# A change to a kernel

A Trainium2 kernel in raw Bass. Each change is traced through the code before it is run; then its result is given, and at the end why.

## The inputs

The reference program's inputs, by name, type and shape:

~~~text
x: float32 [4, 512, 128]
ctx_512: float32 [4, 77, 64]
g_xattn: float32 [4]
g_ffn: float32 [4]
L0_xattn_Wq: float32 [128, 128]
L0_xattn_bq: float32 [128]
L0_xattn_Wk: float32 [64, 128]
L0_xattn_bk: float32 [128]
L0_xattn_Wv: float32 [64, 128]
L0_xattn_bv: float32 [128]
L0_xattn_Wo: float32 [128, 128]
L0_xattn_bo: float32 [128]
L0_ffn_w1: float32 [512, 128]
L0_ffn_b1: float32 [512]
L0_ffn_w2: float32 [128, 512]
L0_ffn_b2: float32 [128]
L0_ffn_gamma: float32 [128]
L0_ffn_beta: float32 [128]
L1_xattn_ln1_g: float32 [128]
L1_xattn_ln1_b: float32 [128]
L1_xattn_ln2_g: float32 [128]
L1_xattn_ln2_b: float32 [128]
L1_xattn_a1_wq: float32 [16, 128, 32]
L1_xattn_a1_wk: float32 [16, 128, 32]
L1_xattn_a1_wv: float32 [16, 128, 32]
L1_xattn_a1_li1_w: float32 [512, 128]
L1_xattn_a1_li1_b: float32 [128]
L1_xattn_a1_lnx_g: float32 [128]
L1_xattn_a1_lnx_b: float32 [128]
L1_xattn_a1_lny_g: float32 [128]
L1_xattn_a1_lny_b: float32 [128]
L1_xattn_a1_ln3_g: float32 [128]
L1_xattn_a1_ln3_b: float32 [128]
L1_xattn_a1_li2_w: float32 [128, 512]
L1_xattn_a1_li2_b: float32 [512]
L1_xattn_a1_li3_w: float32 [512, 128]
L1_xattn_a1_li3_b: float32 [128]
L1_xattn_a2_wq: float32 [16, 128, 32]
L1_xattn_a2_wk: float32 [16, 64, 32]
L1_xattn_a2_wv: float32 [16, 64, 32]
L1_xattn_a2_li1_w: float32 [512, 128]
L1_xattn_a2_li1_b: float32 [128]
L1_xattn_a2_lnx_g: float32 [128]
L1_xattn_a2_lnx_b: float32 [128]
L1_xattn_a2_lny_g: float32 [64]
L1_xattn_a2_lny_b: float32 [64]
L1_xattn_a2_ln3_g: float32 [128]
L1_xattn_a2_ln3_b: float32 [128]
L1_xattn_a2_li2_w: float32 [128, 512]
L1_xattn_a2_li2_b: float32 [512]
L1_xattn_a2_li3_w: float32 [512, 128]
L1_xattn_a2_li3_b: float32 [128]
L1_ffn_Wq: float32 [16, 8, 128]
L1_ffn_bq: float32 [16, 8]
L1_ffn_Wk: float32 [16, 8, 128]
L1_ffn_bk: float32 [16, 8]
L1_ffn_Wv: float32 [16, 8, 128]
L1_ffn_bv: float32 [16, 8]
L1_ffn_We: float32 [8, 128, 128]
L1_ffn_be: float32 [8, 128]
L1_ffn_Wsw: float32 [8, 128]
L1_ffn_bsw: float32 [8]
L1_ffn_gamma: float32 [128]
L1_ffn_beta: float32 [128]
L2_xattn_Wq: float32 [128, 128]
L2_xattn_bq: float32 [128]
L2_xattn_Wk: float32 [64, 128]
L2_xattn_bk: float32 [128]
L2_xattn_Wv: float32 [64, 128]
L2_xattn_bv: float32 [128]
L2_ffn_rW1: float32 [128, 256]
L2_ffn_rb1: float32 [256]
L2_ffn_rW2: float32 [256, 4]
L2_ffn_rb2: float32 [4]
L2_ffn_We1: float32 [4, 128, 512]
L2_ffn_be1: float32 [4, 512]
L2_ffn_We2: float32 [4, 512, 128]
L2_ffn_be2: float32 [4, 128]
L3_xattn_Wq: float32 [128, 128]
L3_xattn_Wkv: float32 [256, 64]
L3_xattn_Wo: float32 [128, 128]
L3_ffn_Wqkv: float32 [384, 128]
L3_ffn_bqkv: float32 [384]
L3_ffn_Wo: float32 [128, 128]
L3_ffn_bo: float32 [128]
L3_ffn_g1: float32 [128]
L3_ffn_be1: float32 [128]
L3_ffn_g2: float32 [128]
L3_ffn_be2: float32 [128]
L3_ffn_Wg: float32 [8, 128]
L3_ffn_W1: float32 [8, 128, 512]
L3_ffn_b1: float32 [8, 512]
L3_ffn_W2: float32 [8, 512, 128]
L3_ffn_b2: float32 [8, 128]
~~~

## The kernel

This version passes the check below. Parts that the changes do not touch are left out, as marked.

~~~python
from contextlib import ExitStack
import concourse.bass as bass
import numpy as np
from concourse import mybir
F32 = mybir.dt.float32
BF16 = mybir.dt.bfloat16
ALU = mybir.AluOpType
ACT = mybir.ActivationFunctionType
AX = mybir.AxisListType
B, S, D = 4, 512, 128
C, KC = 64, 77
HEADS = 16
# ... lines 13 to 89 left out
def program(nc, xT, ctxT, const, packs, l2w, w1, w2, out, tables):
    ctx = ExitStack()
    with ctx:
# ... lines 93 to 96 left out
        ps = ctx.enter_context(nc.psum_tensor("ps", [128, 8, 512], F32))
# ... lines 98 to 100 left out
        def scb(i):
            return PSB[2 + i]
        def aux(u):
            return PSB[6 + u]
        ncst = sum(n for _, n in CONST)
# ... lines 106 to 112 left out
        for g, items in GROUPS.items():
            wt[g] = sb("w_" + g, [128, sum(c for _, _, c in items)])
# ... lines 115 to 119 left out
        identb = sb("identb", [128, 128], BF16)
        w1q = sb("w1q", [128, 512], BF16)
# ... lines 122 to 176 left out
        VECTOR = Steps(sem("vector_steps"), tables[2])
# ... lines 178 to 202 left out
        def rbank(x):
            return scb(x % 3)
# ... lines 205 to 344 left out
        def _(sp):
# ... lines 346 to 377 left out
                first_matrix(k)
            sp.wait_ge(answered, 16 * TILES)
            for n in range(B):
                sp.dma_start(big[:, n, :].rearrange("p (t d) -> p t d", t=4),
                             answers[512 * n:512 * n + 512, :].rearrange("(t p) d -> p t d", p=128))\
                    .then_inc(gathered[n], 16)
            for n in range(B):
                sp.wait_ge(*VECTOR["out", n])
                sp.dma_start(out[:, 512 * n:512 * n + 512], x_of(n)).then_inc(stored, 16)
            sp.wait_ge(stored, 16 * B)
        @block.gpsimd
        def _(pool):
            def turn(n):
                pool.wait_ge(turn_ended, 4 * n)
                pool.sem_inc(clearing, 1)
                for steps in ALL:
                    pool.sem_clear(steps.sem)
                pool.sem_clear(l2_loaded)
                pool.sem_inc(turn_begins, 1)
            def keep():
                for n in range(32):
                    j = ktile_of(n)
                    diag = prob(n)[:, :, 128 * j:128 * j + 128]
                    pool.wait_ge(*TENSOR["a1", "den", n])
                    pool.affine_select(diag, diag, pattern=[[0, 4], [-1, 128]], compare_op=ALU.is_gt, fill=0.0,
                                       base=0, channel_multiplier=1).then_inc(*POOL.did("a1", "mask", n))
            def columns_of_ones():
                pool.wait_ge(*TENSOR["a1", "AV", 31])
                for u in U:
                    own = vt[:] if u == 0 else vt1
                    for h in (0, 1):
                        ins = pool.tensor_copy(own[:, :, 256 * h:256 * h + 256],
                                               K["col8"][:, 256 - 256 * h:512 - 256 * h].unsqueeze(1).to_broadcast([128, 4, 256]))
                    ins.then_inc(*POOL.did("l1f", "ones", u))
            def keep_past():
                for n in range(32):
                    j = n % 4
                    diag = prob(n)[:, :, 128 * j:128 * j + 128]
                    pool.wait_ge(*SCALAR["l1f", "exp", n, 3])
                    pool.affine_select(diag, diag, pattern=[[0, 4], [1, 128]], compare_op=ALU.is_ge, fill=0.0,
                                       base=0, channel_multiplier=-1).then_inc(*POOL.did("l1f", "mask", n))
            def ones_beside(tag, free):
                for u in U:
                    if free:
                        pool.wait_ge(*TENSOR[free, u])
                    for h in (0, 1):
                        ins = pool.tensor_copy(vx[:, u, 256 * h:256 * h + 256], K["col8"][0:KC, 256 - 256 * h:512 - 256 * h])
                    ins.then_inc(*POOL.did(tag, "ones", u))
            turn(1)
            with pool.Fori(0, TURNS) as t:
                ones_beside("l0x", None)
                keep()
                columns_of_ones()
                keep_past()
                ones_beside("l3x", "l2x y")
                turn(t + 2)
                POOL.n = 0
            pool.memset(shares, 0.0).then_inc(*POOL.did("l3f zeros"))
            for i in range(B):
                pool.wait_ge(*VECTOR["l3f qkv", "q", i])
                pool.wait_ge(*VECTOR["l3f qkv", "k", 3])
                if i >= 2:
                    pool.wait_ge(*TENSOR["l3f S", i - 2])
                for j in (2, 3):
                    ins = pool.tensor_tensor(prods(i, j), qT[:, 0, i, :], keyed(j), ALU.mult)
                ins.then_inc(*POOL.did("l3f prod", i))
            pool.wait_ge(*TENSOR["l3f S", 3])
            for k in (3, 5, 15):
                ins = pool.memset(table(k), 0.0)
            ins.then_inc(*POOL.did("moe zeros"))
            pool.wait_ge(filled, 32)
            for i in range(16):
                pool.wait_ge(*VECTOR["moe where"])
                pool.wait_ge(*SCALAR["moe tokens", i // 4] if i < 15 else SCALAR["moe token tile"])
                pool.indirect_dma_start(by_expert, bass.IndirectOffsetOnAxis(ap=where[:, i:i + 1], axis=0), tokens(i),
                                        None).then_inc(scattered, 16)
            for k in range(TILES):
                pool.wait_ge(*VECTOR["moe answer", k])
                pool.indirect_dma_start(answers, bass.IndirectOffsetOnAxis(ap=token_of(k), axis=0), answer(k), None)\
                    .then_inc(answered, 16)
# ... lines 458 to 463 stand in the diff
                    pe.matmul(lin(u), K["centre"], src(u), start=True, stop=True).then_inc(*TENSOR.did(tag, "c", u))
# ... lines 465 to 470 stand in the diff
                    if h and h[0] == "R":
                        pe.wait_ge(*VECTOR[tag, "max", h[1], h[2]])
                    elif h and h[0] == "turned":
                        pe.wait_ge(*SCALAR[tag, "shift", h[1]])
                    elif h:
                        pe.wait_ge(*SCALAR[tag, "exp", h[1], h[2]])
                def rowscores(u, a):
                    i, hf = a // 2, a % 2
                    x = cplace("R", u, a)
                    free(x)
                    if a == 0:
                        pe.wait_ge(*VECTOR[tag, "kv", u])
                        pe.wait_ge(*VECTOR[tag, "q", u])
                    for b in (0, 1):
                        c = 2 * hf + b
                        at = slice(32 * c, 32 * c + 32)
                        if dh == 8:
                            mm = pe.matmul(PSB[cbank(x) + b][:, 0:4 * KC], qT[at, u, 0, 128 * i:128 * i + 128],
                                           kt[at, u].rearrange("p k t -> p (k t)"), start=True, stop=True,
                                           tile_position=(32 * c, 0))
                        else:
                            mm = pe.matmul(PSB[cbank(x) + b][:, 0:4 * KC], qT[:, u, c, 128 * i:128 * i + 128],
                                           apart(u)[:, c], start=True, stop=True)
                    mm.then_inc(*TENSOR.did(tag, "R", u, a))
                def turned(u):
                    x = cplace("turned", u)
                    pe.wait_ge(*VECTOR[tag, "cut", u])
                    free(x)
                    for i in range(4):
                        mm = pe.transpose(PSB[cbank(x)].bitcast(BF16)[:, 128 * i:128 * i + 128],
                                          cut[:, i].rearrange("p c r -> p (c r)"), identb[:])
                    mm.then_inc(*TENSOR.did(tag, "turned", u))
                def colscores(u, a):
                    k, hf = a // 2, a % 2
                    x = cplace("T", u, a)
                    free(x)
                    if a == 0:
                        pe.wait_ge(*SCALAR[tag, "shift", u])
                    for less in (False, True):
                        for b in (0, 1):
                            c = 2 * hf + b
                            at = slice(32 * c, 32 * c + 32)
                            keys = minus[at, k:k + 1].to_broadcast([32, KC]) if less else kt[at, u, k, :]
                            query = shift[at, u, :] if less else qT[at, u, 0 if dh == 8 else k, :]
                            mm = pe.matmul(PSB[cbank(x) + b][0:KC, :], keys, query, start=not less, stop=less,
                                           tile_position=(32 * c, 0))
                    mm.then_inc(*TENSOR.did(tag, "T", u, a))
                def sums(u, k):
                    if dh == 8:
                        return
                    pe.wait_ge(*SCALAR[tag, "exp", u, 2 * k + 1])
                    if u and k == 0:
                        pe.wait_ge(*SCALAR[tag, "den", 0])
                    for c in range(4):
                        mm = pe.matmul(PSB[1][32 * c:32 * c + 32, :],
                                       K["col8"][0:KC, 128 * k + 32 * c:128 * k + 32 * c + 32], cprob(u, k)[:, c, :],
                                       start=k == 0, stop=k == 3, tile_position=(0, 32 * c), skip_group_check=True)
                    mm.then_inc(*TENSOR.did(tag, "den", u, k))
                def values(u, k):
                    if dh == 8:
                        pe.wait_ge(*SCALAR[tag, "exp", u, 2 * k + 1])
                        if u and k % 2 == 0:
                            pe.wait_ge(*SCALAR[tag, "kept", 0, k // 2])
                    elif u or k:
                        pe.wait_ge(*SCALAR[tag, "o", u if k else 0, (k - 1) % 4])
                    for c in range(4):
                        at = 128 * k + 32 * c
                        mm = pe.matmul(PSB[k // 2 if dh == 8 else 0][32 * c:32 * c + 32, :], vx[:, u, at:at + 32],
                                       cprob(u, k)[:, c, :], start=dh == 32 or k % 2 == 0, stop=dh == 32 or k % 2 == 1,
                                       tile_position=(0, 32 * c), skip_group_check=True)
                    mm.then_inc(*TENSOR.did(tag, "AV", u, k))
                def heads(u, hf):
                    x = 34 + u
                    if hf == 0:
                        free_late(x)
                    pe.wait_ge(*SCALAR[tag, "kept", u, hf])
                    to = PSB[cbank(x)][:, 0:64].rearrange("p (i c k) -> p i c k", i=4, c=4)
                    source = (xn if hf == 0 else sq)[:, u, :]
                    for i in range(4):
                        mm = pe.matmul(to[:, i, :, 2 * hf:2 * hf + 2], source[:, 128 * i:128 * i + 128],
# ... lines 551 to 601 left out
            def attend():
# ... lines 603 to 616 left out
                def turned(Q):
# ... lines 618 to 620 left out
                    for i in range(4):
                        mm = pe.transpose(rbank(x).bitcast(BF16)[:, 128 * i:128 * i + 128],
                                          cut[:, i].rearrange("p c r -> p (c r)"), identb[:])
# ... lines 624 to 689 left out
            def attend_past(token_values, logits):
# ... lines 691 to 704 left out
                def diagonals(p, h):
                    x, lo = pplace(p, h), 128 * ktile_past(p)
                    for b in (0, 1):
                        mm = pe.matmul(PSB[pbank(x) + b][:, lo:lo + 128], identb[:], beyond[:], start=False, stop=True)
                    mm.then_inc(*TENSOR.did("l1f", "R", p, h))
                def turned(Q):
# ... lines 711 to 714 left out
                    for i in range(4):
                        mm = pe.transpose(PSB[pbank(x)].bitcast(BF16)[:, 128 * i:128 * i + 128],
                                          cut[:, i].rearrange("p c r -> p (c r)"), identb[:])
# ... lines 718 to 752 left out
                def heads(u, hf):
                    bank = 3 - 2 * u
                    pe.wait_ge(*(VECTOR["l1f", "raised", 7] if u == 0 else VECTOR["l1f", "later", 0]))
                    pe.wait_ge(*SCALAR["l1f", "kept", 2 * u + hf])
                    to = PSB[bank][:, 0:64].rearrange("p (i c k) -> p i c k", i=4, c=4)
# ... lines 758 to 761 left out
                def spread_out(tag, u, bank):
                    pe.wait_ge(*VECTOR["l1f", tag, u])
                    for i in range(4):
                        mm = pe.matmul(PSB[bank][:, 128 * i:128 * i + 128], xn[:, u, 128 * i:128 * i + 128], ident, start=True,
# ... lines 766 to 812 left out
            def chunks4(tag, w, src, ready, last_reader):
                for u in U:
                    for r in ready(u):
                        pe.wait_ge(*r)
                    for c in range(4):
                        if u:
                            pe.wait_ge(*last_reader(c))
                        pe.matmul(scb(c), w[:, 128 * c:128 * c + 128], src(u), start=True, stop=True)\
# ... lines 821 to 828 left out
            def context_kv(tag, wk, wv, src, dh):
                for u in U:
                    for g in range(4 if dh == 32 else 1):
                        pe.matmul(scb(2 * u)[:, KC * g:KC * g + KC], wk[:, 128 * g:128 * g + 128], src[:, u, :],
                                  start=True, stop=True)
                    nv = 512 if dh == 32 else 128
                    pe.matmul(scb(2 * u + 1)[0:KC, 0:nv], src[:, u, :], wv[:, 0:nv], start=True, stop=True)\
# ... lines 836 to 846 left out
            def experts(tag, E, W1, W2, src):
                def up(n):
                    e, u = n // 2, n % 2
                    for c in range(4):
                        if n:
                            pe.wait_ge(*SCALAR[tag + " act", (n - 1) // 2, (n - 1) % 2, c])
                        mm = pe.matmul(scb(c), W1(e)[:, 128 * c:128 * c + 128], src(u), start=True, stop=True)
# ... lines 854 to 888 left out
            with pe.Fori(0, TURNS) as t:
                pe.wait_ge(*VECTOR["begin", 1])
                context_kv("l0x", W["l0"]["Wk"], W["l0"]["Wv"], cs, 8)
                norm("l0x", lambda u: xs[:, u, :], lambda u: VECTOR["begin", u])
                linear("l0x q", W["l0"]["Wq"], lambda u: xn[:, u, :], lambda u: [VECTOR["l0x", "n", u]])
                cross("l0x", 8)
                linear("l0x y", W["l0"]["Wo"], lambda u: xn[:, u, :], lambda u: [VECTOR["l0x", "o", u]])
                for u in U:
                    pe.wait_ge(*VECTOR["l0x res", u])
# ... lines 898 to 900 left out
                for u in U:
                    pe.wait_ge(*VECTOR["l0f q1", u])
                    auxb = aux(u).bitcast(BF16)
                    for i in range(4):
                        mm = pe.transpose(auxb[:, 128 * i:128 * i + 128], tq(u)[:, 128 * i:128 * i + 128], identb[:])
                    mm.then_inc(*TENSOR.did("l0f q1T", u))
                for u in U:
                    pe.wait_ge(*VECTOR["l0f xq", u])
                    for i in range(4):
                        if u:
                            pe.wait_ge(*VECTOR["l0f h", 0, i])
                        pe.matmul(scb(i), xq(u)[:, 128 * i:128 * i + 128], w1q[:], start=True, stop=True)\
                            .then_inc(*TENSOR.did("l0f h", u, i))
                for u in U:
                    pe.wait_ge(*VECTOR["l0f q2", u])
                    for i in range(4):
                        if u:
                            pe.wait_ge(*SCALAR["l0f xq2", 0, i])
                        sbb = scb(i).bitcast(BF16)
                        for c in range(4):
                            mm = pe.transpose(sbb[:, 128 * c:128 * c + 128],
                                              tq2(u)[:, 512 * i + 128 * c:512 * i + 128 * c + 128], identb[:])
# ... lines 923 to 966 left out
                norm("l1c", lambda u: x1[:, u, :], lambda u: VECTOR["a1 x1", u])
                norm("l1d", lambda u: x1[:, u, :], lambda u: VECTOR["l1c x1", u])
# ... lines 969 to 999 left out
                def turned_hot(u):
                    pe.wait_ge(*VECTOR["l1f hot", u])
                    bank = (1, 2)[u]
                    if u:
                        pe.wait_ge(*VECTOR["l1f o", 1])
                    for i in range(4):
                        mm = pe.transpose(PSB[bank].bitcast(BF16)[0:E1, 128 * i:128 * i + 128], hot(u)[:, i, :], identb[:])
# ... lines 1007 to 1014 left out
                def chosen(n):
# ... lines 1016 to 1020 left out
                    pe.matmul(PSB[3 + n % 3], identb[0:E1, e:e + 1].to_broadcast([E1, 128]), hotT(u), start=True, stop=True)\
# ... lines 1022 to 1058 left out
                context_kv("l2x", w["Wk"], w["Wv"], cs, 8)
                norm("l2x", lambda u: xs[:, u, :], lambda u: VECTOR["l1f res", u])
                linear("l2x q", w["Wq"], lambda u: xn[:, u, :], lambda u: [VECTOR["l2x", "n", u]])
                for u in U:
                    pe.wait_ge(*VECTOR["l2x q", u])
                    pe.wait_ge(*VECTOR["l2x", "kv", 1])
                    for i in range(4):
                        mm = pe.matmul(scb(u)[:, KC * i:KC * i + KC], qT[:, u, 0, 128 * i:128 * i + 128],
                                       kt[:, u, 0, :], start=True, stop=True)
                    mm.then_inc(*TENSOR.did("l2x S", u))
                for u in U:
                    pe.wait_ge(*VECTOR["l2x nrm", u])
                    for i in range(4):
                        mm = pe.transpose(aux(u)[0:KC, 128 * i:128 * i + 128], pX(u)[:, 0, i, :], ident)
                    mm.then_inc(*TENSOR.did("l2x T", u))
                for u in U:
                    pe.wait_ge(*SCALAR["l2x ev", u])
                    pe.matmul(lin(u), vx[:, u, 0:128], sq[0:KC, u, :], start=True, stop=True)\
                        .then_inc(*TENSOR.did("l2x y", u))
                pe.transpose(scb(3)[0:E2, 0:128], w["be2"], ident).then_inc(*TENSOR.did("l2f b2"))
                norm("l2f", lambda u: xs[:, u, :], lambda u: VECTOR["l2x res", u])
                for u in U:
                    pe.wait_ge(*VECTOR["l2f", "n", u])
                    if u:
                        pe.wait_ge(*VECTOR["l2f b2"])
                    for c in range(2):
                        mm = pe.matmul(scb(2 * u + c), w["rW1"][:, 128 * c:128 * c + 128], xn[:, u, :], start=True,
                                       stop=True)
                    mm.then_inc(*TENSOR.did("l2f r", u))
                for u in U:
                    pe.wait_ge(*SCALAR["l2f r", u])
# ... lines 1090 to 1093 left out
                    mm.then_inc(*TENSOR.did("l2f logits", u))
                pe.wait_ge(l2_loaded, 16)
                def up(n):
                    e, u = n // 2, n % 2
                    for c in range(4):
                        if n:
                            pe.wait_ge(*SCALAR["l2f act", n - 1, c])
                        pe.matmul(scb(c), l2e[:, 512 * e + 128 * c:512 * e + 128 * c + 128], xn[:, u, :], start=True,
                                  stop=True).then_inc(*TENSOR.did("l2f up", n, c))
                def down(n):
                    e, u = n // 2, n % 2
                    pe.wait_ge(*SCALAR["l2f act", n, 3])
                    if e:
                        pe.wait_ge(*VECTOR["l2f out", n - 2])
# ... lines 1108 to 1112 left out
                    mm.then_inc(*TENSOR.did("l2f down", n))
                up(0)
                for n in range(2 * E2):
# ... lines 1116 to 1118 left out
                    if n == 2:
                        cw_turn("l2f", E2)
                for u in U:
                    pe.wait_ge(*VECTOR["l2f cwT", u])
                    pe.wait_ge(*VECTOR["l2f out", 2 * E2 - 2 + u])
# ... lines 1124 to 1128 left out
                    mm.then_inc(*TENSOR.did("l2f sum", u))
                w = W["l3"]
                pe.wait_ge(loaded["l3"], 16)
                context_kv("l3x", w["Wk"], w["Wv"], cs, 8)
                norm("l3x", lambda u: xs[:, u, :], lambda u: VECTOR["l2f res", u])
                linear("l3x q", w["Wq"], lambda u: xn[:, u, :], lambda u: [VECTOR["l3x", "n", u]])
                cross("l3x", 8)
                linear("l3x y", w["Wo"], lambda u: xn[:, u, :], lambda u: [VECTOR["l3x", "o", u]])
# ... lines 1137 to 1293 left out
        def _(act):
# ... lines 1295 to 1393 left out
            def mlp(tag, b2):
                gelu_set()
                for u in U:
                    for c in range(4):
                        act.wait_ge(*TENSOR[tag + " h", u, c])
                        A(hid[u][:, c, :], scb(c), ACT.Gelu, bias=b2[:, c:c + 1])\
                            .then_inc(*SCALAR.did(tag + " gelu", u, c))
                exp_set()
            def experts(tag, E, b1, func):
                for n in range(2 * E):
# ... lines 1404 to 1406 left out
                    for c in range(4):
                        act.wait_ge(*TENSOR[tag + " up", e, u, c])
                        A(hid[u][:, c, :], scb(c), func, bias=b1[:, 4 * e + c:4 * e + c + 1])\
# ... lines 1410 to 1432 left out
            with act.Fori(0, TURNS) as t:
                exp_set()
                norm("l0x")
                cross("l0x", 8)
# ... lines 1437 to 1443 left out
                for u in U:
                    for i in range(4):
                        act.wait_ge(*TENSOR["l0f q2T", u, i])
                        A(xq2(u)[:, :, 128 * i:128 * i + 128],
                          scb(i).bitcast(BF16)[:, 0:512].rearrange("p (c s) -> p c s", c=4), ACT.Identity)\
# ... lines 1449 to 1464 left out
                norm("l1c")
# ... lines 1466 to 1492 left out
                norm("l2x")
                for u in U:
                    act.wait_ge(*VECTOR["l2x sub", u])
                    A(pX(u)[:, 0], pX(u)[:, 0], ACT.Exp).then_inc(*SCALAR.did("l2x exp", u))
                for u in U:
                    act.wait_ge(*TENSOR["l2x T", u])
                    A(sq[0:KC, u, :], aux(u)[0:KC, :], ACT.Identity).then_inc(*SCALAR.did("l2x ev", u))
                act.wait_ge(loaded["l2"], 16)
                norm("l2f")
                gelu_set()
                for u in U:
                    act.wait_ge(*TENSOR["l2f r", u])
                    for c in range(2):
                        ins = A(hid[u][:, c, :], scb(2 * u + c), ACT.Gelu, bias=W["l2"]["rb1"][:, c:c + 1])
                    ins.then_inc(*SCALAR.did("l2f r", u))
                def hidden_values(n):
                    e, u = n // 2, n % 2
                    act.wait_ge(*TENSOR["l2f down", n - 2] if e else TENSOR["l2f logits", u])
                    for c in range(4):
                        act.wait_ge(*TENSOR["l2f up", n, c])
                        A(hid[u][:, c, :], scb(c), ACT.Gelu, bias=W["l2"]["be1"][:, 4 * e + c:4 * e + c + 1])\
                            .then_inc(*SCALAR.did("l2f act", n, c))
# ... lines 1515 to 1517 left out
                for u in U:
                    act.wait_ge(*VECTOR["l2f sub", u])
                    A(lg(u, E2), lg(u, E2), ACT.Exp).then_inc(*SCALAR.did("l2f e", u))
# ... lines 1521 to 1524 left out
                norm("l3x")
                cross("l3x", 8)
# ... lines 1527 to 1595 left out
        def _(v):
# ... lines 1597 to 1613 left out
            def context_kv(tag, bk, dh):
                for u in U:
                    v.wait_ge(*TENSOR[tag, "kv", u])
                    keys, vals = scb(2 * u), scb(2 * u + 1)
# ... lines 1618 to 1623 left out
                    elif tag == "l2x":
# ... lines 1625 to 1876 left out
            v.tensor_copy(identb[:], K["ident"])
# ... lines 1878 to 1884 left out
            for a, (w, wq) in enumerate(((W["l0"]["w1T"], w1q[:]), (W["l0"]["w2T"], w2q[:].rearrange("p c f -> p (c f)")))):
# ... lines 1886 to 1894 left out
            v.tensor_copy(beforeb[:], K["before"])
# ... lines 1896 to 1900 left out
            with v.Fori(0, TURNS) as t:
# ... lines 1902 to 1905 left out
                context_kv("l0x", W["l0"]["bk"], 8)
                norm("l0x", lambda u: xn[:, u, :])
                for u in U:
                    v.wait_ge(*TENSOR["l0x q", u])
                    v.tensor_scalar(qT[:, u, 0, :], lin(u), W["l0"]["bq"], 8 ** -0.5, ALU.add, ALU.mult)\
                        .then_inc(*VECTOR.did("l0x", "q", u))
                cross("l0x", 8, W["l0"]["bv"])
                v.wait_ge(gated, 1)
                for u in U:
                    v.wait_ge(*TENSOR["l0x y", u])
                    residual("l0x res", u, lin(u), 0, W["l0"]["bo"])
# ... lines 1917 to 1933 left out
                for u in U:
                    for i in range(4):
                        v.wait_ge(*TENSOR["l0f h", u, i])
                        v.scalar_tensor_tensor(hid[u][:, i, :], scb(i), sm(u, 50 + i, 1), W["l0"]["b1r"], ALU.mult,
# ... lines 1938 to 1982 left out
                norm("l1c", lambda u: x1[:, u, :])
                affine("l1c x1", lambda u: x1[:, u, :], lambda u: x1[:, u, :], w["ln2_g"], w["ln2_b"])
                norm("l1d", lambda u: xn[:, u, :])
                affine("a2 in", lambda u: xn[:, u, :], lambda u: xn[:, u, :], w["a2_lnx_g"], w["a2_lnx_b"])
                for u in U:
                    for c in range(4):
                        v.wait_ge(*TENSOR["a2 q", u, c])
                        v.tensor_scalar(qT[:, u, c, :], scb(c), 32 ** -0.5, None, ALU.mult)\
# ... lines 1991 to 2089 left out
                context_kv("l2x", w["bk"], 8)
                norm("l2x", lambda u: xn[:, u, :])
                for u in U:
                    v.wait_ge(*TENSOR["l2x q", u])
                    v.tensor_scalar(qT[:, u, 0, :], lin(u), w["bq"], None, ALU.add).then_inc(*VECTOR.did("l2x q", u))
                for u in U:
                    v.wait_ge(*TENSOR["l2x S", u])
                    softmax_sub(scb(u)[:, 0:4 * KC].rearrange("p (j k) -> p j k", j=4), pX(u)[:, 0], sm(u, 0, 4), 2)\
                        .then_inc(*VECTOR.did("l2x sub", u))
                for u in U:
                    v.wait_ge(*SCALAR["l2x exp", u])
# ... lines 2101 to 2103 left out
                    v.tensor_tensor(pX(u)[:, 0], pX(u)[:, 0], bc(s, KC), ALU.mult).then_inc(*VECTOR.did("l2x nrm", u))
                for u in U:
                    v.wait_ge(*TENSOR["l2x y", u])
                    residual("l2x res", u, lin(u), 2, w["bv"])
                v.wait_ge(*TENSOR["l2f b2"])
                v.tensor_copy(part[0:E2, 0, 0:128], scb(3)[0:E2, 0:128]).then_inc(*VECTOR.did("l2f b2"))
                norm("l2f", lambda u: xn[:, u, :])
                for u in U:
                    v.wait_ge(*TENSOR["l2f logits", u])
# ... lines 2113 to 2120 left out
                    v.tensor_tensor(hv, hv, h2, ALU.add).then_inc(*VECTOR.did("l2f sub", u))
                for u in U:
                    v.wait_ge(*SCALAR["l2f e", u])
# ... lines 2124 to 2127 left out
                    v.tensor_tensor(view(u, 64, E2), lgv, hv, ALU.mult).then_inc(*VECTOR.did("l2f cw", u))
                v.wait_ge(*VECTOR.last())
                def weighed(n):
                    e, u = n // 2, n % 2
                    v.wait_ge(*TENSOR["l2f down", n])
                    if e:
                        v.wait_ge(*VECTOR["l2f out", n - 2])
# ... lines 2135 to 2138 left out
                    last.then_inc(*VECTOR.did("l2f out", n))
                for n in range(2 * E2):
                    weighed(n)
                    if n == 2:
                        cw_turned("l2f", E2)
                for u in U:
                    v.wait_ge(*TENSOR["l2f sum", u])
                    residual("l2f res", u, aux(u), 6)
                context_kv("l3x", 0.0, 8)
                norm("l3x", lambda u: xn[:, u, :])
                for u in U:
                    v.wait_ge(*TENSOR["l3x q", u])
                    v.tensor_scalar(qT[:, u, 0, :], lin(u), 8 ** -0.5, None, ALU.mult)\
                        .then_inc(*VECTOR.did("l3x", "q", u))
                cross("l3x", 8)
                for u in U:
                    v.wait_ge(*TENSOR["l3x y", u])
                    residual("l3x res", u, lin(u), 3)
# ... lines 2157 to 2317 left out
def declare(nc):
    def arg(name, shape):
        return nc.dram_tensor(name, shape, F32, kind="ExternalInput").ap()
    packs = {g: arg("in_" + g, (128, sum(c for _, _, c in items))) for g, items in GROUPS.items()}
    return (arg("in_x", (128, B * S)), arg("in_ctx", (C, B * KC)), arg("in_const", (128, sum(n for _, n in CONST))),
            packs, arg("in_l2w", (128, 2 * E2 * 512)), arg("in_w1", (128, E3, 512)), arg("in_w2", (128, E3, 512)),
            nc.dram_tensor("out_0", (128, B * S), F32, kind="ExternalOutput").ap())
def layout(i):
# ... lines 2326 to 2376 left out
    out["in_const"] = np.concatenate([table[k] for k, _ in CONST], axis=1)
    return {k: np.ascontiguousarray(v) for k, v in out.items()}
def kernel(**inputs):
# ... lines 2380 to 2382 left out
    trial, nc = (bacc.Bacc("TRN2", target_bir_lowering=False, num_devices=1) for _ in range(2))
# ... lines 2384 to 2386 left out
~~~

## The check

Each version is built for the chip and then run in the instruction-level simulator with its race detector on. The run must end, and the outputs must be finite and agree with the reference within bounds. A version can fail by a data race, a semaphore race, a deadlock, NaN or inf, wrong values, a read of memory that it has not written, or a refusal by the build. The simulator fills memory that was never written with NaN and refuses most reads of bytes that still belong to an earlier tile. The race detector takes semaphore waits and drains, with what follows from them, as order. Queue order serves between TensorE's matmuls and transposes, except in the row-tile case below; on another engine it does not order a compute instruction's write after an earlier compute instruction's read, whatever the distance. It also counts as data races, when nothing orders them, two engines on one PSUM bank and 32-partition quadrant, reads included; two matmuls from different row tiles of one tiling mode into one bank and quadrant; and two Pool instructions in which different Q7 cores both read or both write the same 16 partitions, the cores being counted from each operand's start partition. A wait on an engine's compute instruction covers its earlier compute instructions. Most reads of SBUF or PSUM bytes last written under another tensor's name are refused, padding included.

## Change 1, to the kernel above

~~~diff
--- before.py
+++ after.py
@@ -458,6 +458,9 @@
         @block.tensor
         def _(pe):
             ident = K["ident"]
+            def busy(bank, n):
+                for _ in range(n):
+                    pe.matmul(bank, identb[:], w1q[:], start=True, stop=True)
             def norm(tag, src, ready, dim=128):
                 for u in U:
                     pe.wait_ge(*ready(u))
@@ -465,6 +468,7 @@
                 for u in U:
                     pe.wait_ge(*SCALAR[tag, "sq", u])
                     pe.matmul(aux(u), K["mean"], sq[:, u, :], start=True, stop=True).then_inc(*TENSOR.did(tag, "v", u))
+                busy(scb(3), 6)
             def cross(tag, dh):
                 def free(x):
                     h = cbefore(x)
~~~

### Trace

1. The diff, in order.
   - Hunk 1 adds `busy(bank, n)`: n matmuls with `identb[:]` as stationary operand and `w1q[:]` as moving operand, `start=True, stop=True`, into a given PSUM bank. No wait and no increment.
   - Hunk 2 calls `busy(scb(3), 6)` at the end of Tensor's `norm`, after both `"v"` matmuls. `scb(3)` is `PSB[5]`, so each `norm` now writes PSUM bank 5 six times.

2. Are the operands legal and written? `identb` is [128, 128] BF16 and `w1q` is [128, 512] BF16, so the output is [128, 512] fp32: 2048 bytes per partition, exactly one bank. Vector fills `identb` by `v.tensor_copy(identb[:], K["ident"])` and `w1q` in the loop over `w1T`/`w2T`, both before `with v.Fori`. Tensor's first `norm` waits on `VECTOR["begin", u]`, which the printed order places after them. Operands close clean.

3. Do the six writes disturb each other? All come from one engine with a full 128-row tile, and the Trainium skill's page on PSUM says matmul writes land in issue order. No row-tile conflict arises, and each has `start=True`, so nothing accumulates. The values are never meant to be read.

4. Do added instructions upset the semaphore counts? They carry no `then_inc`, so `TENSOR.did` numbers stay as they were. The `"v"` increments precede them. No wait changes its meaning.

5. The remaining question is who uses bank 5 around each `norm`. Take `norm("l0x")`. Just before it, Tensor runs `context_kv("l0x", ...)`: for u = 1 it writes `scb(2 * u + 1)[0:KC, 0:nv]`, that is `scb(3)`, partitions 0 to 76, columns 0 to 127. Vector reads it in its own `context_kv`: `keys, vals = scb(2 * u), scb(2 * u + 1)` after `v.wait_ge(*TENSOR[tag, "kv", u])`.

6. What does Tensor wait on between that write and `busy`? `pe.wait_ge(*ready(u))` is `VECTOR["begin", u]`; Tensor's own wait names `"begin", 1` before `context_kv`, so it cannot cover the later read. The next wait is `SCALAR["l0x", "sq", u]`. Tensor then issues `"v"` and `busy`. No printed wait names `VECTOR["l0x", "kv", 1]` here; it appears only later, in `rowscores`. Scalar's `norm` body is left out, so whether `"sq"` waits on Vector is not visible. What it needs by name is the centred result, `TENSOR[tag, "c", u]`.

7. A second site: `norm("l2f")`. Tensor issues `pe.transpose(scb(3)[0:E2, 0:128], w["be2"], ident)` immediately before it. Vector's order is `residual("l2x res", 0, ...)`, `residual("l2x res", 1, ...)`, then `v.wait_ge(*TENSOR["l2f b2"])` and `v.tensor_copy(part[0:E2, 0, 0:128], scb(3)[0:E2, 0:128])`. Tensor's `norm` is released by `VECTOR["l2x res", u]`, increments that precede the copy. Then `busy` overwrites bank 5.

8. Does a later wait protect it? `pe.wait_ge(*VECTOR["l2f b2"])` stands in the `rW1` loop under `if u:`, exactly before `scb(2 * u + c)` reaches `scb(3)` at u = 1. That wait comes after `busy`, so it does nothing for it. `VECTOR["l2f", "n", u]` would also cover the copy, but it too is waited on after `norm`; and it needs `"v"`, which Tensor issues before `busy`.

9. Consequence by hand: after `"l2x res", 1`, Vector may still be reading bank 5, quadrant 0, while Tensor runs c, waits for Scalar's sq, runs v and then six full-bank writes. If Tensor arrives first, `part` receives identity-times-`w1q` values in place of `be2` transposed. The Trainium skill's PSUM page counts a TensorE write and a VectorE read in one bank and quadrant as a collision. A typical delay by Scalar's square is timing, not order.

10. Other sites, briefly. `norm("l2x")` and `norm("l3x")` repeat step 5, each following a `context_kv` whose u = 1 values lie in `scb(3)`. For `l1c` and `l1d` the earlier users of bank 5 are in lines left out.

11. Weighing. The unordered write to bank 5 against Vector's `context_kv` read is met in the first turn, and the `be2` copy repeats the pattern later. Wrong values could follow from the same overwrite, but the race detector meets the missing order first. The residual doubt is an unseen Vector wait inside Scalar's `"sq"`. The forecast is a data race on PSUM bank 5.

Verdict before the run: it fails with a data race (chance of passing: 7 in 100).

### Result

The version failed with a data race.

~~~text
PsumBankConflict: PSUM bank conflict (core 0): PE WRITE(ps) and the earlier DVE READ(ps) both use PSUM bank 5, partitions 0-31, and nothing orders them: the earlier instruction is DVE instruction #38 and engine PE is only synchronized with DVE instructions through #22.
Prior Instruction I-7290 : DVE TensorCopy out=[dt.float32@vx_set+920:[[1024, 77], [32, 4], [1, 8]]] in=[dt.float32@ps_set+2584:[[4096, 77], [32, 4], [1, 8]]]  update:S[vector_steps]++1
Current Instruction I-860 :  PE Matmult out=[dt.float32@ps_set+2560:[[4096, 128], [1, 512]]] in=[dt.bfloat16@w1q_set:[[512, 128], [1, 512]], dt.bfloat16@identb_set:[[128, 128], [1, 128]]] start_tensor_calc=True stop_tensor_calc=True tile_size=(128, 128) tile_position=(0, 0) 
~~~

## Trying a fix

Steps 5 and 6 found it: I-860 is a `busy` matmul filling `scb(3)` from element 2560; I-7290, DVE #38, is Vector's `"l0x"` values copy reading 77 partitions there from 2584. PE is synchronized only through #22. Step 7's `be2` site needs the same cure.

~~~diff
--- before.py
+++ after.py
@@ -468,6 +468,6 @@
                 for u in U:
                     pe.wait_ge(*SCALAR[tag, "sq", u])
+                    busy(aux(u), 3)
                     pe.matmul(aux(u), K["mean"], sq[:, u, :], start=True, stop=True).then_inc(*TENSOR.did(tag, "v", u))
-                busy(scb(3), 6)
             def cross(tag, dh):
                 def free(x):
~~~

The six matmuls stay in `norm`, three per `u`, but enter the bank that the `"v"` matmul overwrites next. Whatever orders older readers of `aux(u)` before `"v"` orders them here, and new readers await `"v"`, which restores the values. Bank 5 is untouched at every call, and semaphore counts stay. The remaining risk is a `norm` in left-out lines where `w1q` or `identb` is no longer valid. Chance of passing: 88 in 100.

The patched version passed the check.

The run confirms the cure on all executed paths of the simulator check; the patched version was not run on a chip. Each filler group shares the waits of the `"v"` matmul behind it, so no wait is added. The filler at the end of `norm` is given up: three matmuls now precede each `"v"`. "Vector's `"l0x"` values copy" is likely, not shown, since the message prints no tag. `"v"` covers the filler's whole output, since both write the same operand, `aux(u)`.

## Why change 1 failed

The deciding rule, in the check's text, is that two engines on one PSUM bank and 32-partition quadrant need an order, whichever bytes they touch. Before the change, `norm` wrote no bank that `context_kv` or the `be2` copy was still reading. After the `be2` copy, the printed write to `scb(3)` in the `rW1` loop stood behind `VECTOR["l2f b2"]` under `if u:`. After `context_kv`, `rowscores` waits on `VECTOR[tag, "kv", u]` before its first matmul for each u, though the banks that `cbank` gives it are in left-out lines.

A chip can be harmed: the PSUM page measures a TensorE write against a VectorE read there as `PSUM_COLLISION` with wrong read data, and an early write would also replace the values. Not run on a chip.

The trace in hindsight. The forecast of change 1 was right, and steps 5 and 6 decided it. Step 6 left open whether `"sq"` carried a hidden Vector wait, since Scalar's `norm` body is left out; the message settles it for the pair it names. The `be2` copy of steps 7 and 8 was not named by the message and was not run as a failure of its own; in the patched version no filler writes bank 5, so that site is mended with the other. Step 8's "it needs `"v"`" rests on left-out lines, and so does step 2's claim about the printed order, since the line that increments `"begin"` is not printed.

To carry over. When filler matmuls are added to a shared helper, list for every call which other engine last read or wrote the chosen PSUM bank and quadrants, or has yet to read values there, and check that a wait already taken by Tensor covers that access; a wait that stands after the helper does not. A bank that the helper itself overwrites next, behind the same waits, needs no new order, provided that the overwrite covers all partitions and columns that the filler writes and that the two matmuls are from the same row tile in one tiling mode.
